# A change to a kernel

A Trainium2 kernel in Tile for eight cores. Each change is traced through the code before it is run; then its result is given, and at the end why.

## The inputs

From the reference program:

~~~python
kernel_name = 'mk_metaformer_d2_conv_nchw1024_r4_6d2b71'
~~~

The reference program's inputs, by name, type and shape, before any split over the cores:

~~~text
x: bfloat16 [16, 256, 16, 16]
L0_conv_conv_w: bfloat16 [8, 8]
L0_conv_conv_b: bfloat16 [8]
L0_conv_gn_w: bfloat16 [8]
L0_conv_gn_b: bfloat16 [8]
L0_ffn_gate_w: bfloat16 [8, 256]
L0_ffn_w1: bfloat16 [8, 512, 256]
L0_ffn_w2: bfloat16 [8, 256, 512]
L0_ffn_w3: bfloat16 [8, 512, 256]
L1_conv_weight: bfloat16 [256, 256]
L1_conv_bias: bfloat16 [256, 1]
L1_ffn_gate_w: bfloat16 [256, 8]
L1_ffn_gate_b: bfloat16 [8]
L1_ffn_w1: bfloat16 [8, 256, 1024]
L1_ffn_b1: bfloat16 [8, 1024]
L1_ffn_w2: bfloat16 [8, 1024, 256]
L1_ffn_b2: bfloat16 [8, 256]
~~~

## The kernel

This version passes the check below. Parts that the changes do not touch are left out, as marked.

~~~python
import heapq
from concourse import mybir
import concourse.bass as bass
from concourse.dve_ops import TENSOR_MUL_SAT
from concourse.kernels.custom_comms.mesh import tile_mesh_allgather_device
BF = mybir.dt.bfloat16
F32 = mybir.dt.float32
F16 = mybir.dt.float16
U32 = mybir.dt.uint32
I32 = mybir.dt.int32
AF = mybir.ActivationFunctionType
OP = mybir.AluOpType
AX = mybir.AxisListType
ET = mybir.EngineType
E = 8
BIG = 3.0e38
HOP = 0.16
SLACK = 0.6
LAG = 0.5
def input_shard_spec():
    return {"x": (("core_a", "core_b", "hbm"), None, None, None)}
def kernel(tc, ins, outs):
    nc = tc.nc
    PS = bass.MemoryType.PSUM
    with (
        tc.tile_pool(name="const", bufs=1) as cp,
        tc.tile_pool(name="work", bufs=1) as wp,
        tc.tile_pool(name="small0", bufs=1) as s0,
        tc.tile_pool(name="small1", bufs=1) as s1,
        tc.tile_pool(name="psum", bufs=1, space=PS) as pp,
    ):
        Kernel(tc, nc, ins, outs[0], cp, wp, (s0, s1), pp).run()
class Kernel:
    def __init__(self, tc, nc, ins, out, cp, wp, sps, pp):
        self.tc, self.nc, self.ins, self.out = tc, nc, ins, out
        self.cp, self.wp, self.sps, self.pp = cp, wp, sps, pp
        self.yrn = 0
        self.done = {}
# ... lines 39 to 45 stand in the diff
    def ps(self, shape, dt=F32):
        return self.bank(shape, dt, f"m{self.b}")
    def w(self, shape, dt, name, tag=None, bufs=1):
        return self.wp.tile(shape, dt, name=f"{name}{self.b}", tag=f"{tag or name}{self.b}", bufs=bufs)
    def weave(self, streams):
        heap, free, waiting = [], {}, {}
        done = self.done
        n = 0
        for start, b, g in streams:
            heapq.heappush(heap, (start + LAG * b, n, b, g, start))
            n += 1
        while heap:
            _, i, b, g, t = heapq.heappop(heap)
            if g in waiting:
                if any(c not in done for c in waiting[g]):
                    heapq.heappush(heap, (t + 0.1 + LAG * b, i, b, g, t + 0.1))
                    continue
                t = max([t] + [done[c] for c in waiting.pop(g)])
            self.image(b)
            try:
                y = next(g)
            except StopIteration:
                done[g] = t
# ... lines 69 to 75 stand in the diff
                waiting[g] = y[1:]
            else:
                start = max(t, free.get(y[0], 0.0))
                free[y[0]] = start + y[1]
                t = start + y[1] + (SLACK if g in self.sides else HOP) if len(y) == 2 else t + y[2]
            heapq.heappush(heap, (t + LAG * b, i, b, g, t))
    def loads(self):
        nc, cp, ins = self.nc, self.cp, self.ins
        nc.scalar.preload_act_table(AF.Silu)
        x_d = ins["x"]
        self.xin = []
        for b in range(2):
            self.image(b)
            self.xin.append(self.w([128, 2, 2, 256], BF, "xin", tag="yTp"))
            nc.sync.dma_start_transpose(out=self.xin[b][:, 0], in_=x_d[b].rearrange("c h w -> c (h w)"))
        self.image(0)
# ... lines 92 to 96 left out
        self.cb_row = cp.tile([1, 256], BF, name="cb_row")
        self.b1_n = cp.tile([128, 1024], BF, name="b1_n")
        self.b2_n = cp.tile([128, 256], BF, name="b2_n")
# ... lines 100 to 110 left out
        self.w1t = cp.tile([128, 2, E, 512], BF, name="w1t", tag="w1t")
        self.w3t = cp.tile([128, 2, E, 512], BF, name="w3t")
        self.w2t = cp.tile([128, 4, E, 256], BF, name="w2t")
        self.cwt = cp.tile([128, 2, 256], BF, name="cwt")
        self.u1 = cp.tile([128, E, 2, 1024], BF, name="u1")
        self.u2 = cp.tile([128, E, 8, 256], BF, name="u2")
# ... lines 117 to 121 left out
        nc.sync.dma_start(out=self.cb_row[:], in_=ins["L1_conv_bias"].rearrange("c o -> o c"))
        nc.vector.memset(self.b1_n[:], 0.0)
        nc.vector.memset(self.b2_n[:], 0.0)
        nc.sync.dma_start(out=self.b1_n[0:8], in_=ins["L1_ffn_b1"][:, :])
        nc.sync.dma_start(out=self.b2_n[0:8], in_=ins["L1_ffn_b2"][:, :])
        for q in range(4):
            s = slice(2 * q, 2 * q + 2)
            nc.sync.dma_start(out=self.u1[:, s], in_=ins["L1_ffn_w1"][s].rearrange("e (k p) f -> p e k f", p=128))
            nc.sync.dma_start(out=self.u2[:, s], in_=ins["L1_ffn_w2"][s].rearrange("e (k p) f -> p e k f", p=128))
    def constants(self):
        nc, cp = self.nc, self.cp
        g, v = nc.gpsimd, nc.vector
        one_f = self.one_f = cp.tile([128, 128], F32, name="one_f")
        v.memset(one_f[:], 1.0)
        idf = self.idf = cp.tile([128, 128], F32, name="idf")
        g.affine_select(out=idf[:], in_=one_f[:], pattern=[[-1, 128]], compare_op=OP.is_equal, fill=0.0, base=0, channel_multiplier=1)
        bdf = self.bdf = cp.tile([128, 16, 8], F32, name="bdf")
        g.affine_select(out=bdf[:], in_=one_f[:].rearrange("p (g c) -> p g c", c=8), pattern=[[-8, 16], [0, 8]], compare_op=OP.is_ge, fill=0.0, base=0, channel_multiplier=1)
        g.affine_select(out=bdf[:], in_=bdf[:], pattern=[[8, 16], [0, 8]], compare_op=OP.is_ge, fill=0.0, base=7, channel_multiplier=-1)
        self.bdm = bdf[:].rearrange("p g c -> p (g c)")
        self.negh = cp.tile([128, 4], F32, name="negh")
        v.memset(self.negh[:], -0.5)
# ... lines 144 to 151 stand in the diff
        v.memset(self.pool_s[:], 0.0)
    def constants_dve(self):
        nc, cp, v, idf = self.nc, self.cp, self.nc.vector, self.idf
        idb = self.idb = cp.tile([128, 128], BF, name="idb")
        v.tensor_copy(idb[:], idf[:])
        for t in range(2):
            v.reduce_sum(self.pool_s[:, t, t * 8:t * 8 + 8], idf[:].rearrange("p (q w) -> p q w", w=16), axis=AX.X)
            v.reduce_sum(self.pool_s[:, t, 16:32], idf[:].rearrange("p (q w) -> p w q", w=16), axis=AX.X)
        v.tensor_scalar_mul(self.pool_s[:], self.pool_s[:], 1.0 / 16.0)
        self.rep = cp.tile([8, 16, 8], BF, name="rep")
        v.tensor_copy(self.rep[:], idb[0:8, 0:8].unsqueeze(1).to_broadcast([8, 16, 8]))
    def constants_conv(self):
        nc, cp = self.nc, self.cp
        v = nc.vector
        rp_ps = self.bank([128, 512], F32, "m1")
# ... lines 167 to 170 left out
        v.tensor_mul(self.wbd[:], self.bdf[:], prm[:, 0:8].unsqueeze(1).to_broadcast([128, 16, 8]))
# ... lines 172 to 178 left out
        nc, cp, prm = self.nc, self.cp, self.prm
# ... lines 180 to 204 left out
    def constants_pool(self):
        nc, cp = self.nc, self.cp
        g = nc.gpsimd
        self.iota8 = cp.tile([128, 8], F32, name="iota8")
        g.iota(self.iota8[:], pattern=[[1, 8]], base=0, channel_multiplier=0, allow_small_or_imprecise_dtypes=True)
        self.iota1 = cp.tile([128, 512], F16, name="iota1")
        g.iota(self.iota1[:], pattern=[[1, 512]], base=1, channel_multiplier=0, allow_small_or_imprecise_dtypes=True)
        self.upper = cp.tile([128, 128], BF, name="upper")
        g.affine_select(out=self.upper[:], in_=self.onebb[:], pattern=[[1, 128]], compare_op=OP.is_ge, fill=0.0, base=0, channel_multiplier=-1)
    def constants_gate(self):
        nc, cp = self.nc, self.cp
        v = nc.vector
        gc = self.gc = cp.tile([128, 2, 2, 8], F32, name="gc")
        gp = self.bank([128, 1024], BF, "xg")
        for k in range(2):
            nc.tensor.transpose(gp[:, k * 8:k * 8 + 8], self.gate0_n[:, k * 128:(k + 1) * 128], self.idb[0:8, 0:8])
        v.tensor_copy(gc[:, 1], self.gate1_b[:])
        v.tensor_copy(gc[:, 0].rearrange("p k e -> p (k e)"), gp[:, 0:16])
        sg = self.bank([128, 512], F32, "xg")
        for k in range(2):
            nc.tensor.matmul(sg[:, 0:16], lhsT=self.one_f[:], rhs=gc[:, :, k], start=(k == 0), stop=(k == 1))
        nc.tensor.matmul(sg[:, 16:24], lhsT=self.onebb[0:1, :], rhs=self.gb_row[:], start=True, stop=True)
        yield
        for k in range(2):
            v.scalar_tensor_tensor(out=gc[:, :, k], in0=sg[:, 0:16].rearrange("p (l e) -> p l e", l=2), scalar=-1.0 / 256.0, in1=gc[:, :, k], op0=OP.mult, op1=OP.add)
# ... lines 230 to 235 stand in the diff
        nc.scalar.activation(t[:], src, AF.Tanh, scale=0.5, bias=bias)
        d = self.sp.tile(shape, F32, name=tag + "d")
        nc.vector.tensor_scalar(out=d[:], in0=t[:], scalar1=-1.0, scalar2=1.0, op0=OP.mult, op1=OP.add)
        nc.vector.reciprocal(d[:], d[:])
        nc.vector.scalar_tensor_tensor(out=dst, in0=t[:], scalar=1.0, in1=d[:], op0=OP.add, op1=OP.mult)
    def stats(self, mv, src, n):
        st = self.sp.tile([128, 4, 6], F32, name="st")
        for t in range(n):
            self.nc.vector.bn_stats(st[:, t], src[:, t])
        for t in range(n):
            self.nc.vector.bn_aggr(mv[:, t, 0:2], st[:, t])
    def rstd_dve(self, mv, nm, eps):
        v = self.nc.vector
        v.tensor_scalar_add(mv[:, :, 1], mv[:, :, 1], eps)
        v.tensor_scalar_mul(nm, mv[:, :, 0], -1.0)
    def rstd_pool(self, mv, nm):
        g = self.nc.gpsimd
        g.tensor_tensor(out=mv[:, :, 1], in0=mv[:, :, 1], in1=self.negh[:, 0:2], op=OP.pow)
        g.tensor_mul(mv[:, :, 2], nm, mv[:, :, 1])
    def norm_act(self, dst, src, mv):
        self.nc.scalar.activation(dst, src, AF.Identity, bias=mv[:, 2:3], scale=mv[:, 1:2])
    def norm_dve(self, dst, src, mv):
        self.nc.vector.tensor_scalar(out=dst, in0=src, scalar1=mv[:, 1:2], scalar2=mv[:, 2:3], op0=OP.mult, op1=OP.add)
    def transposes(self, tp, src, ident, ks=(0, 1)):
        for k in ks:
            for t in range(2):
                self.nc.tensor.transpose(tp[:, k, t * 128:(t + 1) * 128], src[:, t, k * 128:(k + 1) * 128], ident[:])
    def conv0(self):
        nc, sp, cp, pp_ = self.nc, self.sp, self.cp, self.pp
        v, g, a, T = nc.vector, nc.gpsimd, nc.scalar, nc.tensor
        xk = [self.xin[b][:, 0] for b in range(2)]
        mv0, nm = sp.tile([128, 4, 3], F32, name="mv0"), sp.tile([128, 4], F32, name="nm0")
# ... lines 268 to 284 left out
        xp = [self.bank([128, 4, 256], F32, "cv", "hg"[b]) for b in range(2)]
# ... lines 286 to 309 left out
        u0, u1 = gts[0][0], gts[1][0]
# ... lines 311 to 333 left out
        A, Bc, rs = (sp.tile([128, 2, 4], F32, name=n) for n in ("A", "Bc", "rs"))
        st = sp.tile([128, 4, 6], F32, name="st")
# ... lines 336 to 362 left out
        yp = self.bank([128, 512], F32, "y")
        T.transpose(yp[0:4, 0:128], ym[:], self.idf[:])
        bw = [self.wp.tile([128, 4, 128], F32, name=f"bw{r}", tag=f"bw{r}") for r in range(2)]
# ... lines 366 to 370 left out
        yr, yb = sp.tile([4, 16], F32, name="yrm"), sp.tile([4, 16, 8], F32, name="yb")
# ... lines 372 to 396 left out
        x1T = [self.wp.tile([128, 2, 256], F32, name=f"x1T{b}") for b in range(2)]
# ... lines 398 to 409 left out
    def warm(self, n, tag):
        junk = self.bank([128, 512], F32, "warm", tag)
        for _ in range(n):
            self.nc.tensor.matmul(junk[:], lhsT=self.idb[:], rhs=self.w1t[:, 0, 0], start=True, stop=True)
    def front(self):
        nc = self.nc
        x1p, x1T = self.conv0()
        mv = self.sp.tile([128, 4, 3], F32, name="mvf")
        nm = self.sp.tile([128, 4], F32, name="nm0")
        xh = [self.wp.tile([128, 2, 256], BF, name=f"xh{b}") for b in range(2)]
        acc = [self.wp.tile([128, 2, 256], F32, name=f"acc{b}") for b in range(2)]
        lp = self.logits(0, x1T)
        self.warm(2, "h")
        for b in range(2):
            m = mv[:, 2 * b:2 * b + 2]
            n = nm[:, 2 * b:2 * b + 2]
            self.stats(m, x1p[b], 2)
            self.rstd_dve(m, n, 1e-5)
            self.rstd_pool(m, n)
        r = self.choose(0, lp, mv, 2)
        for t in range(2):
            self.norm_act(xh[0][:, t], x1p[0][:, t], mv[:, t])
        self.warm(2, "h")
        self.positions(r)
        for b in range(2):
# ... lines 435 to 473 stand in the diff
        yield from self.load(1, b, r)
# ... lines 475 to 482 stand in the diff
            for t in range(2):
                for k in range(2):
                    o = (2 * b + t) * 8
                    self.nc.tensor.matmul(lp[:, o:o + 8], lhsT=x[:, k, t * 128:(t + 1) * 128], rhs=self.gc[:, l, k], start=(k == 0), stop=(k == 1))
        return lp
    def choose(self, l, lp, mv, nb):
        nc, sp = self.nc, self.sp
        v, n = nc.vector, 2 * nb
        lg = sp.tile([128, n, 8], F32, name=f"lg{nb}")
        if l == 0:
            v.tensor_copy(lg[:].rearrange("p t e -> p (t e)"), lp[:, 0:8 * n])
        else:
            for t in range(n):
                v.scalar_tensor_tensor(out=lg[:, t], in0=lp[:, t * 8:t * 8 + 8], scalar=mv[:, t, 1:2], in1=self.gateb[:], op0=OP.mult, op1=OP.add)
        mx = sp.tile([128, n, 8], F32, name=f"mx{nb}")
        ix = sp.tile([128, n, 8], U32, name=f"ix{nb}")
# ... lines 499 to 502 left out
        oh = sp.tile([128, n, 2, 8], F32, name=f"oh{nb}")
        v.tensor_tensor(out=oh[:], in0=self.iota8[:].unsqueeze(1).unsqueeze(1).to_broadcast([128, n, 2, 8]), in1=ix[:, :, 0:2].unsqueeze(3).to_broadcast([128, n, 2, 8]), op=OP.is_equal)
        mk = sp.tile([128, n, 8], BF, name=f"mk{nb}")
        v.tensor_add(mk[:], oh[:, :, 0], oh[:, :, 1])
        rp = self.bank([128, 512], F32, "y") if l == 0 else self.ps([128, 512])
        for b in range(nb):
            o, m0, m1 = 24 * b, mk[:, 2 * b], mk[:, 2 * b + 1]
            nc.tensor.matmul(rp[:, o + 16:o + 24], lhsT=self.onebb[:], rhs=m0, start=True, stop=False)
            nc.tensor.matmul(rp[:, o + 16:o + 24], lhsT=self.onebb[:], rhs=m1, start=False, stop=True)
            nc.tensor.matmul(rp[:, o:o + 8], lhsT=self.upper[:], rhs=m0, start=True, stop=True)
            nc.tensor.matmul(rp[:, o + 8:o + 16], lhsT=self.onebb[:], rhs=m0, start=True, stop=False)
            nc.tensor.matmul(rp[:, o + 8:o + 16], lhsT=self.upper[:], rhs=m1, start=False, stop=True)
        return {"l": l, "nb": nb, "mx": mx, "oh": oh, "mk": mk, "rp": rp, "mv": mv, "pe": [], "pwT": []}
    def positions(self, r):
        nc, sp = self.nc, self.sp
        v, nb, rp = nc.vector, r["nb"], r["rp"]
# ... lines 519 to 530 stand in the diff
            v.tensor_tensor_scan(cs[:, b], self.one_f[:, 0:8], cn[:, b], 0.0, op0=OP.mult, op1=OP.add)
        v.tensor_sub(cs[:], cs[:], cn[:])
        v.tensor_copy(co[:], cs[0:1])
        gpe = sp.tile([128, nb, 2, 8], F32, name=f"gpe{nb}")
        v.tensor_add(gpe[:], rk, cs[:].unsqueeze(2).to_broadcast([128, nb, 2, 8]))
        r.update(ci=ci, co=co, lpos=lpos, gpe=gpe)
    def build(self, r, b, e, sd):
        i = b if r["nb"] == 2 else 0
        for t in range(2):
            o, src = r["pe"][i][:, t, e], self.iota1[:, 0:256]
            if sd is not None:
                o, src = o.shape_from_register(sd), src.shape_from_register(sd)
            self.nc.vector.tensor_scalar(out=o, in0=src, scalar1=r["lpos"][:, i, t, e:e + 1], scalar2=None, op0=OP.is_equal)
    def weights(self, r, b):
        nc, sp = self.nc, self.sp
        v, nb, l = nc.vector, r["nb"], r["l"]
        n = 2 * nb
        i = b if nb == 2 else 0
        if i == 0:
            mx, mv = r["mx"], r["mv"]
            gpo = sp.tile([128, n, 2], F32, name=f"gpo{nb}")
# ... lines 552 to 568 left out
            yield "V", 0.25
            v.scalar_tensor_tensor(out=ex[:], in0=t[:], scalar=1.0, in1=d[:], op0=OP.add, op1=OP.mult)
            yield "V", 0.1
            se = sp.tile([128, n], F32, name=f"se{nb}")
            v.reduce_sum(se[:], ex[:], axis=AX.X)
            if l == 0:
                s2 = sp.tile([128, n], F32, name="s2")
                v.tensor_add(s2[:], ex[:, :, 0], ex[:, :, 1])
                v.scalar_tensor_tensor(out=se[:], in0=se[:], scalar=1e-8, in1=s2[:], op0=OP.mult, op1=OP.add)
                yield "V", 0.3
            yield "V", 0.1
            v.reciprocal(se[:], se[:])
            pr = sp.tile([128, n, 2], F32, name=f"pr{nb}")
            yield "V", 0.1
            v.tensor_mul(pr[:], ex[:, :, 0:2], se[:].unsqueeze(2).to_broadcast([128, n, 2]))
            yield "V", 0.1
            r.update(gpo=gpo, pr=pr)
        gpo, pr = r["gpo"], r["pr"]
        for t in range(2):
            pw = self.wp.tile([128, 2, 512], BF, name="pw", bufs=2)
            q = 2 * i + t
# ... lines 590 to 596 stand in the diff
            nc.scalar.copy(r["pwT"][i][:, :, t * 128:(t + 1) * 128], tp[:])
# ... lines 598 to 707 stand in the diff
                yield "P", 0.15
                yield "A", 0.16, 0.0
            if e + 2 < E:
                self.build(r, b, e + 2, V.shape_register(8 * b + e + 2))
                yield "V", 0.3, 0.0
            up(e, 0)
            yield "P", cost[0]
# ... lines 715 to 730 stand in the diff
            tp = self.ps([128, 2, 256], BF) if half == 0 else self.bank([128, 2, 256], BF, "xg")
            for q in range(2):
                for k in range(2):
                    c = (2 * half + q) * 128
                    T.transpose(tp[:, q, k * 128:(k + 1) * 128], yTp[:, k, c:c + 128], self.idb[:])
            return tp
        down_pe(E - 1)
        yield "P", cost[1], cost[1] + 0.1
        yield "join", side
        tp = transpose(0)
        down_out(E - 1)
        S.copy(ys[:, 0:2], tp[:])
        yield "P", 0.25, 0.0
        yield "A", 0.16, 0.5
        yield "A", 0.48, 0.0
# ... lines 746 to 759 stand in the diff
        tp = transpose(1)
        S.copy(ys[:, 2], tp[:, 0])
        V.tensor_copy(ys[:, 3], tp[:, 1])
        yield "P", 0.25
        yield "A", 0.27
# ... lines 765 to 831 stand in the diff
        if not hasattr(self, "every"):
            self.every = self.cp.tile([128, 2, 2, 8, 256], BF, name="every", tag="w1t")
        tile_mesh_allgather_device(self.tc, self.every[:, b, h], mine[:, h], "R p f -> S p R f", replica_groups=[list(range(8))])
        nc.sync.dma_start(
            out=self.out.rearrange("(r b) (k p) h w -> b k p r (h w)", b=2, k=2)[b, h],
            in_=self.every[:, b, h])
    def run(self):
        self.loads()
# ... lines 840 to 843 stand in the diff
~~~

## The check

Each version is built for the chip and then run in the instruction-level simulator with its race detector on. The run must end, and the outputs must be finite and agree with the reference within bounds. A version can fail by a data race, a semaphore race, a deadlock, NaN or inf, wrong values, a read of memory that it has not written, or a refusal by the build. The simulator fills memory that was never written with NaN and refuses most reads of bytes that still belong to an earlier tile. Tile gives a tile its slot at its first write; tiles of one tag take their slots in the order in which the code first writes them, while other ready work may be reordered; a deadlock over slots is found when the kernel is built.

## Change 1, to the kernel above

~~~diff
--- before.py
+++ after.py
@@ -39,7 +39,7 @@
         self.sides = set()
     def image(self, b):
         self.b, self.sp = b, self.sps[b]
-    BANK = {"h": 0, "g": 4096, "g0": 4096, "g1": 6144, "y": 8192, "xg": 10240, "m0": 12288, "m1": 14336}
+    BANK = {"h": 0, "h1": 2048, "g": 4096, "g1": 6144, "y": 8192, "xg": 10240, "m0": 12288, "m1": 14336}
     def bank(self, shape, dt, name, tag=None):
         tag = tag or name
         return self.pp.tile(shape, dt, name=name, tag=name + tag, offset=self.BANK[tag])
@@ -69,7 +69,8 @@
                 continue
             if y[0] == "spawn":
                 n += 1
-                heapq.heappush(heap, (t + y[2] + LAG * b, n, b, y[1], t + y[2]))
+                bb = y[3] if len(y) > 3 else b
+                heapq.heappush(heap, (t + y[2] + LAG * bb, n, bb, y[1], t + y[2]))
             elif y[0] == "mark":
                 done[y[1]] = t
             elif y[0] == "join":
@@ -144,8 +145,8 @@
         self.onebb = cp.tile([128, 128], BF, name="onebb")
         v.memset(self.onebb[:], 1.0)
         self.yr = []
-        for i in range(3):
-            t = cp.tile([128, 2, 256], BF, name=f"yr{i}")
+        for i in range(2):
+            t = cp.tile([128, 2, 512], BF, name=f"yr{i}")
             v.memset(t[:], 0.0)
             self.yr.append(t)
         self.pool_s = cp.tile([128, 2, 32], F32, name="pool_s")
@@ -230,6 +231,19 @@
         self.gateb = cp.tile([128, 8], F32, name="gateb")
         v.tensor_copy(self.gateb[:], sg[:, 16:24])
         yield
+    def constants_mid(self):
+        nc, cp = self.nc, self.cp
+        cw = self.bank([128, 512], F32, "xx", "m0")
+        for k in range(2):
+            nc.tensor.matmul(cw[:, 0:256], lhsT=self.onebb[:], rhs=self.cwt[:, k], start=(k == 0), stop=(k == 1))
+        nc.tensor.matmul(cw[:, 256:512], lhsT=self.onebb[0:1, :], rhs=self.cb_row[:], start=True, stop=True)
+        for k in range(2):
+            nc.vector.scalar_tensor_tensor(out=self.cwt[:, k], in0=cw[:, 0:256], scalar=-1.0 / 256.0, in1=self.cwt[:, k], op0=OP.mult, op1=OP.add)
+        self.cb_bc = cp.tile([128, 256], BF, name="cb_bc")
+        nc.scalar.copy(self.cb_bc[:], cw[:, 256:512])
+        yield "P", 0.4
+        yield "V", 0.7
+        yield "A", 0.3
     def exp_nonpos(self, dst, src, shape, tag, bias=0.0):
         nc = self.nc
         t = self.sp.tile(shape, F32, name=tag)
@@ -435,39 +449,36 @@
             r["pe"].append(self.wp.tile([128, 2, E, 256], BF, name=f"pe{b}"))
             r["pwT"].append(self.wp.tile([128, 4, 256], BF, name=f"pwT{b}"))
         for e in range(2):
-            self.build(r, 0, e, None)
+            for b in range(2):
+                self.build(r, b, e, None)
         for t in range(2):
             self.norm_act(xh[1][:, t], x1p[1][:, t], mv[:, 2 + t])
         for b in range(2):
             nc.scalar.copy(acc[b][:], x1p[b][:])
-        return acc, xh, r
-    def image_stream(self, b, acc, xh, r):
-        if b == 1:
-            yield "", 0.0, 5.0
-        yield from self.load(0, b, r)
-        if b == 0:
-            side = self.weights(r, b)
-            self.sides.add(side)
-            yield "spawn", side, 1.0
-        else:
-            for e in range(2):
-                self.build(r, b, e, None)
-                yield "V", 0.4
-            yield "join", "ffn00"
-            side = self.weights(r, b)
-            self.sides.add(side)
-            yield "spawn", side, 2.0
-        op_ = yield from self.ffn(0, b, xh[b], r, side)
-        x3T, xh3, mv = yield from self.mid(b, acc[b], op_)
-        lp = self.logits(1, [x3T])
-        yield "P", 0.9
+        self.acc = acc
+        self.x1b = [self.wp.tile([128, 2, 256], BF, name=f"x1b{b}") for b in range(2)]
+        for b in range(2):
+            nc.gpsimd.tensor_copy(self.x1b[b][:], x1T[b][:])
+        return xh, r
+    def joint_stream(self, xh, r):
+        yield from self.load(0, 0, r)
+        side = self.side0(r)
+        self.sides.add(side)
+        yield "spawn", side, 1.0
+        yield from self.ffn0(xh, r, side)
+    def side0(self, r):
+        for b in range(2):
+            yield from self.weights(r, b)
+        yield from self.constants_mid()
+    def image_stream(self, b, op_, opT):
+        x3T, xh3, mv, lp = yield from self.mid(b, op_, opT)
         r = self.choose(1, lp, mv, 1)
-        yield "V", 1.6
+        yield "V", 1.0
         yield "P", 0.2
         self.positions(r)
-        yield "V", 1.2, 0.6
-        r["pe"][b:b + 1] = [self.wp.tile([128, 2, E, 256], BF, name=f"pe{b}")]
-        r["pwT"][b:b + 1] = [self.wp.tile([128, 4, 256], BF, name=f"pwT{b}")]
+        yield "V", 1.0, 0.6
+        r["pe"] = [self.wp.tile([128, 2, E, 256], BF, name=f"pe{b}")]
+        r["pwT"] = [self.wp.tile([128, 4, 256], BF, name=f"pwT{b}")]
         for e in range(2):
             self.build(r, b, e, None)
         yield "V", 0.8, 0.2
@@ -475,8 +486,8 @@
         side = self.weights(r, b)
         self.sides.add(side)
         yield "spawn", side, 1.0
-        yield "join", ("ffn01", "ffn10")[b]
-        yield from self.ffn(1, b, xh3, r, side, out=x3T)
+        yield "join", ("mid1", "ffn10")[b]
+        yield from self.ffn1(b, xh3, r, side, x3T)
     def logits(self, l, xT):
         lp = self.bank([128, 512], F32, "xg") if l == 0 else self.ps([128, 512])
         for b, x in enumerate(xT):
@@ -519,12 +530,15 @@
         n = 2 * nb
         rp4 = rp[:, 0:24 * nb].rearrange("p (b e) -> p b e", e=24)
         rk = rp4[:, :, 0:16].rearrange("p b (t e) -> p b t e", t=2)
-        ci = sp.tile([1, nb, 8], I32, name=f"ci{nb}")
+        ci = sp.tile([1, 8], I32, name=f"ci{nb}")
         co = sp.tile([1, nb, 8], I32, name=f"co{nb}")
-        v.tensor_scalar(out=ci[:], in0=rp4[0:1, :, 16:24], scalar1=1.0, scalar2=None, op0=OP.max)
         cn = sp.tile([128, nb, 8], F32, name=f"cn{nb}")
         cs = sp.tile([128, nb, 8], F32, name=f"cs{nb}")
         v.tensor_copy(cn[:], rp4[:, :, 16:24])
+        if nb == 1:
+            v.tensor_scalar(out=ci[:], in0=rp4[0:1, 0, 16:24], scalar1=1.0, scalar2=None, op0=OP.max)
+        else:
+            v.scalar_tensor_tensor(out=ci[:], in0=cn[0:1, 0], scalar=1.0, in1=cn[0:1, 1], op0=OP.max, op1=OP.max)
         lpos = sp.tile([128, nb, 2, 8], F32, name=f"lpos{nb}")
         v.tensor_mul(lpos[:], rk, r["mk"][:].rearrange("p (b t) e -> p b t e", t=2))
         for b in range(nb):
@@ -590,7 +604,7 @@
             for j in range(2):
                 v.tensor_scalar(out=pw[:, j], in0=self.iota1[:], scalar1=gpo[:, q, j:j + 1], scalar2=pr[:, q, j:j + 1], op0=OP.is_equal, op1=OP.mult)
                 yield "V", 0.33
-            tp = self.ps([128, 4, 128])
+            tp = self.bank([128, 4, 128], F32, "xx", "m0") if l == 0 else self.ps([128, 4, 128])
             for c in range(4):
                 for j in range(2):
                     nc.tensor.matmul(tp[:, c], lhsT=pw[:, j, c * 128:(c + 1) * 128], rhs=self.idb[:], start=(j == 0), stop=(j == 1))
@@ -598,110 +612,203 @@
             yield "P", 0.6
             yield "A", 0.48
     def load(self, l, b, r):
-        i = b if r["nb"] == 2 else 0
-        ci = r["ci"][0:1, i]
-        shapes = [self.load_shapes(l, b, ci, en) for en in (ET.PE, ET.Activation, ET.DVE)]
+        shapes = [self.load_shapes(l, b, r["ci"][0:1], en) for en in (ET.PE, ET.Activation, ET.DVE)]
         r["vo"] = r.get("vo", {})
-        shapes.append(self.load_offsets(r["vo"], b, r["co"][0:1, i]))
-        for g, dt in zip(shapes, (0.0, 0.0, 0.1, 0.4)):
+        for i in range(r["nb"]):
+            shapes.append(self.load_offsets(r["vo"], b + i, r["co"][0:1, i]))
+        for g, dt in zip(shapes, (0.0, 0.0, 0.1, 0.4, 0.5)):
             yield "spawn", g, dt
         yield "join", *shapes[:3]
     def load_shapes(self, l, b, ci, en):
         nc = self.nc
-        base = 8 * b
         _, c = nc.values_load_multi_w_load_instructions(ci, engines=(en,), min_val=1, max_val=256, skip_runtime_bounds_check_because="counts of 256 tokens, at least 1")
-        for h in range(2):
-            r = range(4 * h, 4 * h + 4)
-            if en == ET.DVE:
-                nc.vector.move_shape([nc.vector.shape_register(base + i) for i in r], [[(1, c[i])] for i in r])
-            elif en == ET.PE:
-                nc.tensor.move_shape([nc.tensor.shape_register(base + i) for i in r], [[(1, c[i])] for i in r])
-                if l == 1:
-                    nc.tensor.move_shape([nc.tensor.shape_register(16 + base + i) for i in r], [[(0, c[i])] for i in r])
-            else:
-                nc.scalar.move_shape([nc.scalar.shape_register(base + i) for i in r], [[(1, c[i]), (256, 2)] for i in r])
-                nc.scalar.move_shape([nc.scalar.shape_register(16 + base + i) for i in r], [[(1, c[i]), (256, 4)] for i in r])
-        yield {ET.DVE: "V", ET.PE: "P", ET.Activation: "A"}[en], {ET.DVE: 0.6, ET.PE: 0.6, ET.Activation: 1.5}[en]
+        eng = {ET.DVE: nc.vector, ET.PE: nc.tensor, ET.Activation: nc.scalar}[en]
+        sets = {
+            (0, ET.PE): {0: lambda n: [(1, n)], 8: lambda n: [(2, n)], 16: lambda n: [(1, 2 * n)]},
+            (0, ET.Activation): {16: lambda n: [(1, 2 * n), (512, 2)]},
+            (0, ET.DVE): {0: lambda n: [(1, n)], 16: lambda n: [(1, 2 * n)]},
+            (1, ET.PE): {0: lambda n: [(1, n)], 16: lambda n: [(0, n)]},
+            (1, ET.Activation): {0: lambda n: [(1, n), (256, 2)], 16: lambda n: [(1, n), (256, 4)]},
+            (1, ET.DVE): {0: lambda n: [(1, n)]},
+        }[l, en]
+        for o, shape in sets.items():
+            for h in range(2):
+                r = range(4 * h, 4 * h + 4)
+                eng.move_shape([eng.shape_register(o + 8 * b + i) for i in r], [shape(c[i]) for i in r])
+        yield {ET.DVE: "V", ET.PE: "P", ET.Activation: "A"}[en], {ET.DVE: 0.6, ET.PE: 0.6, ET.Activation: 1.0}[en]
     def load_offsets(self, vo, b, co):
         _, o = self.nc.values_load_multi_w_load_instructions(co, engines=(ET.Pool,), min_val=0, max_val=512, skip_runtime_bounds_check_because="sums of counts of 512 choices")
         vo[b] = o
         yield "G", 0.7
-    def ffn(self, l, b, xh, r, side, out=None):
+    def ffn0(self, xh, r, side):
+        nc, wp = self.nc, self.wp
+        T, S, V, G = nc.tensor, nc.scalar, nc.vector, nc.gpsimd
+        pe, pwT, vo = r["pe"], r["pwT"], r["vo"]
+        yTp = []
+        for b in range(2):
+            self.image(b)
+            yTp.append(self.w([128, 2, 768], BF, "yTp"))
+        self.image(0)
+        xgs, ups, acts, ypk = {}, {}, {}, {}
+        def gather(e):
+            xp = self.bank([128, 2, 512], F32, "xx", "m0")
+            sr, so, s2 = T.shape_register(e), T.shape_register(8 + e), S.shape_register(16 + e)
+            for k in range(2):
+                for b in range(2):
+                    for t in range(2):
+                        T.matmul(xp[:, k].rearrange("p (c b) -> p c b", b=2)[:, :, b].shape_from_register(so), lhsT=xh[b][:, t, k * 128:(k + 1) * 128], rhs=pe[b][:, t, e].shape_from_register(sr), start=(t == 0), stop=(t == 1))
+            xg = xgs[e] = wp.tile([128, 2, 512], BF, name="xgs", bufs=2)
+            S.activation(xg[:].shape_from_register(s2), xp[:].shape_from_register(s2), AF.Copy)
+        def up(e, p, which):
+            sr, s2, v2 = T.shape_register(16 + e), S.shape_register(16 + e), V.shape_register(16 + e)
+            ps = self.bank([128, 2, 512], F32, "up", "hg"[which])
+            w = (self.w1t, self.w3t)[which]
+            for f in range(2):
+                c = slice((2 * p + f) * 128, (2 * p + f + 1) * 128)
+                for k in range(2):
+                    T.matmul(ps[:, f].shape_from_register(sr), lhsT=w[:, k, e, c], rhs=xgs[e][:, k].shape_from_register(sr), start=(k == 0), stop=(k == 1))
+            if which == 0:
+                si = ups[e, p] = wp.tile([128, 2, 512], BF, name="si", bufs=3)
+                S.activation(si[:].shape_from_register(s2), ps[:].shape_from_register(s2), AF.Silu)
+            else:
+                if p == 0:
+                    acts[e] = wp.tile([128, 4, 512], BF, name="aa", tag="a1", bufs=2)
+                for f in range(2):
+                    V.custom_op(TENSOR_MUL_SAT, out=acts[e][:, 2 * p + f].shape_from_register(v2), in0=ps[:, f].shape_from_register(v2), in1=ups[e, p][:, f].shape_from_register(v2), s0=BIG, s1=-BIG)
+        def down_pe(e):
+            sr = T.shape_register(16 + e)
+            yp = ypk[e] = self.bank([128, 2, 512], F32, "yy", "y")
+            for k in range(2):
+                for f in range(4):
+                    T.matmul(yp[:, k].shape_from_register(sr), lhsT=self.w2t[:, f, e, k * 128:(k + 1) * 128], rhs=acts[e][:, f].shape_from_register(sr), start=(f == 0), stop=(f == 3))
+        def down_out(e):
+            s2 = S.shape_register(16 + e)
+            yr = self.yr[e % 2]
+            S.activation(yr[:].shape_from_register(s2), ypk.pop(e)[:].shape_from_register(s2), AF.Copy)
+            for b in range(2):
+                G.tensor_copy(yTp[b][:, :, bass.ds(vo[b][e], 256)], yr[:].rearrange("p k (c b) -> p k c b", b=2)[:, :, :, b])
+        gather(0)
+        yield "P", 0.3
+        yield "A", 0.3
+        for e in range(E):
+            up(e, 0, 0)
+            yield "P", 0.26
+            yield "A", 0.31, 0.0
+            up(e, 0, 1)
+            yield "P", 0.26, 0.26
+            yield "V", 0.45, 0.0
+            if e + 1 < E:
+                gather(e + 1)
+                yield "P", 0.27, 0.27
+                yield "A", 0.31, 0.0
+            if e + 2 < E:
+                self.build(r, 0, e + 2, V.shape_register(e + 2))
+                yield "V", 0.3, 0.0
+            up(e, 1, 0)
+            yield "P", 0.26, 0.26
+            yield "A", 0.31, 0.0
+            if e > 0:
+                down_pe(e - 1)
+                yield "P", 0.52, 0.52
+                down_out(e - 1)
+                yield "A", 0.31, 0.0
+                yield "G", 1.1, 0.0
+            up(e, 1, 1)
+            yield "P", 0.26, 0.26
+            yield "V", 0.45, 0.0
+            if e + 2 < E:
+                self.build(r, 1, e + 2, V.shape_register(e + 2))
+                yield "V", 0.3, 0.0
+        down_pe(E - 1)
+        yield "P", 0.52
+        yield "join", side
+        ys = []
+        for b in range(2):
+            self.image(b)
+            ys.append(self.w([128, 4, 256], BF, "ys", tag="tmp"))
+        def transpose(b, half):
+            tp = self.bank([128, 2, 256], BF, "tp", ("h", "h1")[b])
+            for q in range(2):
+                for k in range(2):
+                    c = (2 * half + q) * 128
+                    T.transpose(tp[:, q, k * 128:(k + 1) * 128], yTp[b][:, k, c:c + 128], self.idb[:])
+            return tp
+        ops = [[self.bank([128, 512], F32, "op", n) for n in names] for names in (("m0", "m1"), ("g", "g1"))]
+        opT = [self.bank([128, 2, 256], F32, "opT", n) for n in ("y", "xg")]
+        def scatter(b, half):
+            for t in range(2):
+                for q in (2 * half, 2 * half + 1):
+                    T.matmul(ops[b][t][:, 0:256], lhsT=pwT[b][:, q, t * 128:(t + 1) * 128], rhs=ys[b][:, q], start=(q == 0), stop=(q == 3))
+        def scatter_T(b):
+            for k in range(2):
+                for q in range(4):
+                    T.matmul(opT[b][:, k], lhsT=ys[b][:, q, k * 128:(k + 1) * 128], rhs=pwT[b][:, q], start=(q == 0), stop=(q == 3))
+        tp = [transpose(b, 0) for b in range(2)]
+        down_out(E - 1)
+        S.copy(ys[0][:, 0:2], tp[0][:])
+        V.tensor_copy(ys[1][:, 0:2], tp[1][:])
+        for b in range(2):
+            scatter(b, 0)
+        yield "P", 2.0
+        for b in range(2):
+            tp = transpose(b, 1)
+            S.copy(ys[b][:, 2], tp[:, 0])
+            V.tensor_copy(ys[b][:, 3], tp[:, 1])
+            scatter(b, 1)
+            scatter_T(b)
+            yield "P", 1.0
+            yield "spawn", self.image_stream(b, ops[b], opT[b]), 0.0, b
+    def ffn1(self, b, xh, r, side, out):
         nc, wp, pp = self.nc, self.wp, self.pp
         yTp = self.w([128, 2, 768], BF, "yTp")
         T, S, V, G = nc.tensor, nc.scalar, nc.vector, nc.gpsimd
         xgs, acts = {}, {}
-        i = b if r["nb"] == 2 else 0
-        pe, pwT = r["pe"][i], r["pwT"][i]
+        pe, pwT = r["pe"][0], r["pwT"][0]
         def gather(e):
             xp = self.bank([128, 2, 256], F32, "xg")
             sr, sa = T.shape_register(8 * b + e), S.shape_register(8 * b + e)
             for k in range(2):
                 for t in range(2):
                     T.matmul(xp[:, k].shape_from_register(sr), lhsT=xh[:, t, k * 128:(k + 1) * 128], rhs=pe[:, t, e].shape_from_register(sr), start=(t == 0), stop=(t == 1))
-            xg = xgs[e] = wp.tile([128, 2, 256], BF, name="xgs", bufs=3)
+            xg = xgs[e] = wp.tile([128, 2, 256], BF, name="xgs1", tag="xgs", bufs=2)
             S.activation(xg[:].shape_from_register(sa), xp[:].shape_from_register(sa), AF.Copy)
         def bias(dst, w, e):
             sr, sr0 = T.shape_register(8 * b + e), T.shape_register(16 + 8 * b + e)
             T.matmul(dst.shape_from_register(sr), lhsT=w, rhs=self.idb[:, e:e + 1].to_broadcast([128, 256]).shape_from_register(sr0), start=False, stop=True)
         def up(e, half):
-            sr, s4, sd = T.shape_register(8 * b + e), S.shape_register(16 + 8 * b + e), V.shape_register(8 * b + e)
-            split = l == 0 and half == 1
-            if split:
-                ps = [self.bank([128, 2, 256], F32, f"g{i}") for i in range(2)]
-            elif half == 1:
-                ps = self.bank([128, 4, 256], F32, "g")
-            else:
-                ps = self.bank([128, 4, 256], F32, "h")
+            sr, s4 = T.shape_register(8 * b + e), S.shape_register(16 + 8 * b + e)
+            ps = self.bank([128, 4, 256], F32, "hg"[half])
             for f in range(4):
-                c = slice(f * 128, (f + 1) * 128)
-                o = ps[f // 2][:, f % 2] if split else ps[:, f]
+                c = slice(half * 512 + f * 128, half * 512 + (f + 1) * 128)
                 for k in range(2):
-                    if l == 0:
-                        w = (self.w1t, self.w3t)[half][:, k, e, c]
-                    else:
-                        w = self.u1[:, e, k, half * 512 + f * 128:half * 512 + (f + 1) * 128]
-                    T.matmul(o.shape_from_register(sr), lhsT=w, rhs=xgs[e][:, k].shape_from_register(sr), start=(k == 0), stop=(l == 0 and k == 1))
-                if l == 1:
-                    bias(o, self.b1_n[:, half * 512 + f * 128:half * 512 + (f + 1) * 128], e)
-            if l == 1:
-                if half == 0:
-                    acts[e] = wp.tile([128, 8, 256], BF, name="a1", bufs=2)
-                S.activation(acts[e][:, 4 * half:4 * half + 4].shape_from_register(s4), ps[:].shape_from_register(s4), AF.Silu)
-            elif half == 0:
-                acts[e] = wp.tile([128, 4, 256], BF, name="si", bufs=2)
-                S.activation(acts[e][:].shape_from_register(s4), ps[:].shape_from_register(s4), AF.Silu)
-            else:
-                a = wp.tile([128, 4, 256], BF, name="aa", tag="a1", bufs=2)
-                for f in range(4):
-                    V.custom_op(TENSOR_MUL_SAT, out=a[:, f].shape_from_register(sd), in0=ps[f // 2][:, f % 2].shape_from_register(sd), in1=acts[e][:, f].shape_from_register(sd), s0=BIG, s1=-BIG)
-                acts[e] = a
+                    T.matmul(ps[:, f].shape_from_register(sr), lhsT=self.u1[:, e, k, c], rhs=xgs[e][:, k].shape_from_register(sr), start=(k == 0), stop=False)
+                bias(ps[:, f], self.b1_n[:, c], e)
+            if half == 0:
+                acts[e] = wp.tile([128, 8, 256], BF, name="a1", bufs=2)
+            S.activation(acts[e][:, 4 * half:4 * half + 4].shape_from_register(s4), ps[:].shape_from_register(s4), AF.Silu)
         ypk = {}
         def down_pe(e):
             sr = T.shape_register(8 * b + e)
             yp = ypk[e] = self.bank([128, 2, 256], F32, "y")
-            nf = 4 if l == 0 else 8
             a = acts.pop(e)
             for k in range(2):
                 c = slice(k * 128, (k + 1) * 128)
-                for f in range(nf):
-                    w = self.w2t[:, f, e, c] if l == 0 else self.u2[:, e, f, c]
-                    T.matmul(yp[:, k].shape_from_register(sr), lhsT=w, rhs=a[:, f].shape_from_register(sr), start=(f == 0), stop=(l == 0 and f == nf - 1))
-                if l == 1:
-                    bias(yp[:, k], self.b2_n[:, c], e)
+                for f in range(8):
+                    T.matmul(yp[:, k].shape_from_register(sr), lhsT=self.u2[:, e, f, c], rhs=a[:, f].shape_from_register(sr), start=(f == 0), stop=False)
+                bias(yp[:, k], self.b2_n[:, c], e)
         def down_out(e):
             sa = S.shape_register(8 * b + e)
-            yr = self.yr[self.yrn % 3]
+            yr = self.yr[self.yrn % 2][:, self.yrn // 2 % 2].rearrange("p (k c) -> p k c", k=2)
             self.yrn += 1
-            S.activation(yr[:].shape_from_register(sa), ypk.pop(e)[:].shape_from_register(sa), AF.Copy)
-            G.tensor_copy(yTp[:, :, bass.ds(r["vo"][b][e], 256)], yr[:])
+            S.activation(yr.shape_from_register(sa), ypk.pop(e)[:].shape_from_register(sa), AF.Copy)
+            G.tensor_copy(yTp[:, :, bass.ds(r["vo"][b][e], 256)], yr)
         def down(e):
             down_pe(e)
             down_out(e)
         gather(0)
         yield "P", 0.15
         yield "A", 0.16
-        cost = (0.3, 0.3) if l == 0 else (0.42, 0.62)
+        cost = (0.42, 0.62)
         for e in range(E):
             if e + 1 < E:
                 gather(e + 1)
@@ -715,16 +822,13 @@
             yield "A", 0.28, 0.0
             up(e, 1)
             yield "P", cost[0]
-            if l == 0:
-                yield "V", 0.6, 0.0
-            else:
-                yield "A", 0.28, 0.0
+            yield "A", 0.28, 0.0
             if e > 0:
                 down(e - 1)
                 yield "P", cost[1]
                 yield "A", 0.16, 0.0
                 yield "G", 0.6, 0.0
-        yield "mark", f"ffn{l}{b}"
+        yield "mark", f"ffn1{b}"
         yield "", 0.0, 0.3
         ys = self.w([128, 4, 256], BF, "ys", tag="tmp")
         def transpose(half):
@@ -746,14 +850,11 @@
         yield "G", 0.6
         op_ = [self.ps([128, 2, 256]), None]
         op_[1] = self.bank([128, 2, 256], F32, "y")
-        mine = self.w([128, 2, 256], BF, "mine", tag="xhT") if l == 1 else None
+        mine = self.w([128, 2, 256], BF, "mine", tag="xhT")
         def scatter(h, half):
             c = slice(h * 128, (h + 1) * 128)
             for q in (2 * half, 2 * half + 1):
-                if l == 1:
-                    T.matmul(op_[h][:, 0], lhsT=ys[:, q, c], rhs=pwT[:, q], start=(q == 0), stop=(q == 3))
-                else:
-                    T.matmul(op_[h][:, 0], lhsT=pwT[:, q, c], rhs=ys[:, q], start=(q == 0), stop=(q == 3))
+                T.matmul(op_[h][:, 0], lhsT=ys[:, q, c], rhs=pwT[:, q], start=(q == 0), stop=(q == 3))
         for h in range(2):
             scatter(h, 0)
         yield "P", 0.53, 0.0
@@ -765,67 +866,64 @@
         for h in range(2):
             scatter(h, 1)
             yield "P", 0.27, 0.27
-            if l == 1:
-                self.finish(b, h, mine, out, op_[h][:, 0])
-                yield "V", 0.34, 0.0
-        return [o[:, 0] for o in op_]
-    def mid(self, b, acc, op_):
+            self.finish(b, h, mine, out, op_[h][:, 0])
+            yield "V", 0.34, 0.0
+    def mid(self, b, op_, opT):
         nc = self.nc
-        v = nc.vector
+        v, g = nc.vector, nc.gpsimd
+        acc = self.acc[b]
         mv = self.sp.tile([128, 2, 3], F32, name="mv", bufs=2)
         nm = self.sp.tile([128, 2], F32, name="nm")
-        def add_stats(dst, src, ps):
+        def stats(mv, src, eps):
             st = self.sp.tile([128, 4, 6], F32, name="st")
             for t in range(2):
-                v.tensor_add(dst[:, t], src[:, t], ps[t])
-                yield "V", 0.34
-            for t in range(2):
-                v.bn_stats(st[:, t], dst[:, t])
+                v.bn_stats(st[:, t], src[:, t])
                 yield "V", 0.34, 0.34
             for t in range(2):
                 v.bn_aggr(mv[:, t, 0:2], st[:, t])
-            yield "V", 0.3, 0.4
-        def finish_stats(eps):
             self.rstd_dve(mv, nm[:], eps)
-            yield "V", 0.15
-            self.rstd_pool(mv, nm[:])
-            yield "G", 0.85
-        def normalize(dst, src):
-            for t in range(2):
-                self.norm_act(dst[:, t], src[:, t], mv[:, t])
-                yield "A", 0.45, 0.45 if t == 0 else 0.45 + HOP
-        yield from add_stats(acc, acc, op_)
-        yield from finish_stats(1e-6)
-        xh2 = self.w([128, 2, 256], BF, "xh")
-        yield from normalize(xh2, acc)
-        xh2T = self.w([128, 2, 256], BF, "xhT")
-        tp = self.ps([128, 2, 256], BF)
-        self.transposes(tp, xh2, self.idb)
-        yield "P", 0.25
-        nc.scalar.copy(xh2T[:, 0], tp[:, 0])
-        yield "A", 0.27, 0.0
-        v.tensor_copy(xh2T[:, 1], tp[:, 1])
-        yield "V", 0.2
-        cvp = self.ps([128, 2, 256])
-        acc3 = self.w([128, 2, 256], F32, "acc3")
-        for t in range(2):
-            for k in range(2):
-                nc.tensor.matmul(cvp[:, t], lhsT=xh2T[:, k, t * 128:(t + 1) * 128], rhs=self.cwt[:, k], start=(k == 0), stop=False)
-            nc.tensor.matmul(cvp[:, t], lhsT=self.onebb[0:1, :], rhs=self.cb_row[:], start=False, stop=True)
-            yield "P", 0.4, 0.4
-        yield "", 0.0, HOP
+            yield "V", 0.4, 0.45
+        o2T = self.w([128, 2, 256], BF, "o2T", tag="xhT")
+        for k in range(2):
+            nc.scalar.copy(o2T[:, k], opT[:, k])
+            yield "A", 0.27, 0.0
+        for t in range(2):
+            v.tensor_add(acc[:, t], acc[:, t], op_[t][:, 0:256])
+            yield "V", 0.34, 0.34
+        accb = self.w([128, 2, 256], F32, "accb", tag="bw")
+        g.tensor_add(accb[:], acc[:], self.cb_bc[:].unsqueeze(1).to_broadcast([128, 2, 256]))
+        yield "G", 1.1, 0.0
+        cvp = self.bank([128, 2, 256], F32, "cvp", ("h", "h1")[b])
+        for t in range(2):
+            for k in range(4):
+                x = (self.x1b[b], o2T)[k // 2]
+                nc.tensor.matmul(cvp[:, t], lhsT=x[:, k % 2, t * 128:(t + 1) * 128], rhs=self.cwt[:, k % 2], start=(k == 0), stop=(k == 3))
+        yield "P", 0.9, 0.0
+        yield from stats(mv, acc, 1e-6)
+        g.tensor_tensor(out=mv[:, :, 1], in0=mv[:, :, 1], in1=self.negh[:, 0:2], op=OP.pow)
+        yield "G", 0.7
+        acc3 = self.w([128, 2, 256], F32, "acc3", tag="acc")
+        for t in range(2):
+            v.scalar_tensor_tensor(out=acc3[:, t], in0=cvp[:, t], scalar=mv[:, t, 1:2], in1=accb[:, t], op0=OP.mult, op1=OP.add)
+            yield "V", 0.34, 0.34
         mv = self.sp.tile([128, 2, 3], F32, name="mv", bufs=2)
-        yield from add_stats(acc3, acc, (cvp[:, 0], cvp[:, 1]))
-        x3T = self.w([128, 2, 256], F32, "x3T", tag="x1T")
+        yield from stats(mv, acc3, 1e-5)
+        self.rstd_pool(mv, nm[:])
+        yield "G", 0.85, 0.0
         tp = self.ps([128, 2, 256], F32)
         self.transposes(tp, acc3, self.idf)
         yield "P", 0.6, 0.0
-        yield from finish_stats(1e-5)
+        x3T = self.w([128, 2, 256], F32, "x3T", tag="x1T")
         nc.scalar.copy(x3T[:], tp[:])
-        yield "A", 0.48, 0.0
+        yield "A", 0.48
+        lp = self.logits(1, [x3T])
+        yield "P", 0.6
+        yield "mark", f"mid{b}"
         xh3 = self.w([128, 2, 256], BF, "xh")
-        yield from normalize(xh3, acc3)
-        return x3T, xh3, mv
+        for t in range(2):
+            self.norm_act(xh3[:, t], acc3[:, t], mv[:, t])
+            yield "A", 0.45, 0.0
+        return x3T, xh3, mv, lp
     def finish(self, b, h, mine, x3T, op_):
         nc = self.nc
         nc.vector.tensor_add(mine[:, h], x3T[:, h], op_)
@@ -840,4 +938,4 @@
         self.constants()
         with self.tc.manual_schedule(engines={ET.PE, ET.Activation, ET.DVE, ET.Pool}):
             state = self.front()
-            self.weave([(0.0, 0, self.image_stream(0, *state)), (1.0, 1, self.image_stream(1, *state))])
+            self.weave([(0.0, 0, self.joint_stream(*state))])
~~~

### Trace

1. Hunks in order.
 - BANK: `h1` at 2048 added, `g0` dropped.
 - weave: a spawn may carry an image number.
 - yr: two [128,2,512] tiles in place of three [128,2,256].
 - constants_mid: centres `cwt` and makes `cb_bc`, through PSUM tag `xx` on m0.
 - front: builds both images' first two `pe`, adds `x1b`, returns xh and r.
 - joint_stream, side0, image_stream: layer 0 handles both images together.
 - positions: `ci` is a maximum over both images.
 - weights: the layer 0 bank becomes `xx`.
 - load: new register sets.
 - ffn0: new. ffn1: layer 1 only, with `xgs` at 2 slots and halves of yr.
 - mid: uses `opT`, `x1b` and centred weights; new tag sharing. run: one stream.

2. PSUM sizes. `xx` [128,2,512] F32 is 4096 B at 12288..16384. `up` covers 0..4096 for h and 4096..8192 for g. `yy` covers 8192..12288. All stay within 16 KiB and do not overlap. Is `g0` still asked for? Its printed user was `f"g{i}"` in the old ffn, now deleted. The omitted conv lines cannot be checked.

3. gather. Per k, the output is one 2 KiB bank with image b on every second column, through register 8+e = (2,n). For b=0, t=0 starts and t=1 adds. Then b=1 starts. By the Trainium skill's PSUM page, `first_mm` clears bits over the bank but not data. Image 0's sum is already complete, so it survives. All 2n columns are written, and the activation reads (1,2n),(512,2): no unwritten element is read.

4. Joint count. `ci` = max(c0, 1, c1), shape [1,8], which fits `r["ci"][0:1]`. An image with fewer tokens has all-zero `pe` columns up to n, because iota1 never equals its lpos there. Early experts are built at full width 256. Later ones are built through V register e+2 = (1,n), and the gather reads n.

5. Registers. Layer 0 sets PE 0-7, 8-15, 16-23; ACT 16-23; DVE 0-7, 16-23. Layer 1 for image 1 overwrites PE 8-15, and for image 0 overwrites 0-7 and 16-23. Could a layer 0 user come later? `load(1,...)` is reached only in image_stream, spawned after `down_out(E - 1)`. Each engine's stream is traced in that order, so this closes.

6. Offsets. `load` joins only `shapes[:3]`; are `vo[0]` and `vo[1]` set in time? They start 0.4 and 0.5 after load, while the shape generators end no earlier than 0.6. First use is `down_out(0)` in trip e=1. They are set.

7. ffn0 trips.
 - e=0: up(0,0,0), up(0,0,1) allocates aa0, gather(1), up(0,1,0), up(0,1,1).
 - e=1: aa1 is allocated; after up(1,1,0), down_pe(0) reads aa0 and down_out(0) writes yr[0].
 - e=2: aa2 needs aa0's slot, whose last reader was in e=1.
 - e=7: no gather; down_pe(6).

 `xgs` with 2 slots: gather(e+1) comes while xgs[e] is live and xgs[e-1] is finished. `si` is consumed at the next up. `yy` is read by down_out before the next down_pe. No slot waits on a later instruction.

8. `xx` is shared by gather, weights and constants_mid. Each writes the tile and issues its readers without a yield between: in weights `nc.scalar.copy(r["pwT"]...` follows the matmuls directly. No interleaving splits a tile's life.

9. down_out copies 256 columns per image from a 512-wide yr, reading beyond 2n. Those bytes are the memset zeros or old finite values. The next expert overwrites the surplus at its exact offset, and after expert 7 the surplus lies beyond 512. The largest write ends at 512+256=768, inside yTp. `transpose(b, 0)` precedes `down_out(7)`: count 7 is at most 256 and the sum is 512, so its offset is at least 256 and columns 0:256 are already final.

10. Tail banks. tp sits on h and h1 (1024 B each), ops on m0, m1, g, g1, opT on y and xg. opT follows down_out(7), which empties yy. The split accumulation q=0,1 then q=2,3 has each op bank to itself, so no other start clears its bits. opT's two k groups run one after the other in one bank. Shapes: lhsT ys [128,128] with rhs pwT [128,256] gives [128,256].

11. Does image 0 trample image 1 meanwhile? mid(0) uses h for cvp and m0 for transposes and logits. Image 1's tp is h1, its ops g and g1, its opT xg. ops[0][1] on m1 is read by mid(0)'s adds; image 1 first touches m1 in mid after its own adds, statistics and conv, having been spawned at least 1.0 later. ffn1(0) takes h (covering h1), g, xg and y only after `join "mid1"`, marked after image 1's cvp, ops and opT have been read. Image 1 still waits for `ffn10`, which `f"ffn1{b}"` marks. No cycle appears.

12. mid's arithmetic. constants_mid subtracts colsum/256 from each cwt row, so (x1+o2)·W' equals (x−mean)·W; multiplying by rstd and adding acc plus bias gives the old acc3. Both cw groups finish before reading. The ACT and DVE reads share one bank of one tile; such pairs are serialised. The `join side` in ffn0 puts cwt and cb_bc writes before any cvp matmul.

13. Tag sharing. acc3 takes acc's slot: acc's last readers are the accb add on Pool and bn_stats, both traced before acc3's first write. accb takes bw, finished in conv0. o2T takes xhT before `mine`. x3T takes x1T, read earlier by logits and the x1b copy. xh3 takes xh after the gathers. None is read later.

14. Legality. `g.tensor_add` and the yTp copies touch SBUF only. `v.tensor_add(acc, acc, op_)` and the acc3 instruction have one PSUM input each. constants_mid's DVE instruction has one PSUM input. Each matmul output is at most 512 columns in one bank. `self.acc` and `self.x1b` are set in front before the stream starts.

15. Layer 1 yr: `self.yr[yrn % 2][:, yrn // 2 % 2]` is [128,512], viewed as [128,2,256]; four rotating halves, all once memset. mv column 2 is unwritten in the first half of mid but unread; in the second, rstd_pool writes it before norm_act.

16. Space. yr +1024, x1b +2048, xgs +1024, si +2048, cb_bc +512, acc3 −4096: about +2.5 KiB per partition. The total cannot be formed with lines omitted.

17. Weighing. No certain fault was met. The riskiest new access is image 0's layer 1 use of h, g, xg and y beside image 1's open tiles, closed by `yield "join", ("mid1", "ffn10")[b]`. Remaining doubt lies in omitted bank users and the total space. The forecast is a pass.

Verdict before the run: it passes the check (chance of passing: 77 in 100).

### Result

The version passed the check.

## Why change 1 passed

A near version deadlocked:

~~~text
concourse.bass_interp.DeadlockException: Deadlock detected!
Tile accb0_1288 (needed by I-1289, InstTensorTensor from kernel.py::895) is waiting for a slot of tag 'bw0' of pool 'work' (bufs=1); all of that tag's slots are held by accb0_1262.
Tile nm_1277 (needed by I-1305, InstTensorScalarPtr from kernel.py::263) is waiting for a slot of tag 'nm' (without tag= or offset=, a tile's tag is its name) of pool 'small0' (bufs=1); all of that tag's slots are held by nm_1256.
If the tiles on a line above must be live at the same time, raise bufs= for their tag or give some of them another tag.
[cut]
~~~

From that version to this one (the hunks that bear on the fault; 7 others are left out):

~~~diff
--- before.py
+++ after.py
@@ -70,5 +70,6 @@
             if y[0] == "spawn":
                 n += 1
-                heapq.heappush(heap, (t + y[2] + LAG * b, n, b, y[1], t + y[2]))
+                bb = y[3] if len(y) > 3 else b
+                heapq.heappush(heap, (t + y[2] + LAG * bb, n, bb, y[1], t + y[2]))
             elif y[0] == "mark":
                 done[y[1]] = t
@@ -759,5 +758,5 @@
             scatter_T(b)
             yield "P", 1.0
-            yield "spawn", self.image_stream(b, ops[b], opT[b]), 0.0
+            yield "spawn", self.image_stream(b, ops[b], opT[b]), 0.0, b
     def ffn1(self, b, xh, r, side, out):
         nc, wp, pp = self.nc, self.wp, self.pp
~~~

The riskiest place is the point where one stream becomes two. `joint_stream` enters `weave` with image number 0, and `weave` calls `self.image(b)` before every `next(g)`. That call sets `self.b`, the suffix on names and tags in `w`, and `self.sp`, the small pool. Image 1's stream therefore needs its own number, which comes from `yield "spawn", self.image_stream(b, ops[b], opT[b]), 0.0, b` and `bb = y[3] if len(y) > 3 else b`.

The near version pushed the parent's `b`, which is 0, for both children. The message shows it: both `accb0_1288` and `accb0_1262` carry suffix 0 and use tag `bw0`, and both `nm` tiles are in `small0`. These tags have one slot. While image 0's `accb` and `nm` were still held, image 1 asked for the same slots. Likely its waiting instructions stood ahead of image 0's remaining readers in the order `manual_schedule` fixes; the printed part does not name that pair. With `bb`, image 1 uses `bw1` and `small1`.

The rule, a live tile keeps its slot and one tag shares `bufs` slots, is in the message and in Tile's tag rule. Seven other hunks differ between the two versions; they are not printed and the message is cut, so what they change is not judged here.

On a chip. No chip run of this version is shown, and a pass in the simulator leaves that open.

The trace in hindsight. The forecast was right. Recounted: the growth in step 16 is 1024+2048+1024+2048+512−4096 = 2560 bytes, and step 15's index gives four halves.

The trace came only partly to the deciding place. Step 1 lists "a spawn may carry an image number", but no later step follows it into `self.image(b)`. Step 13 tests tag reuse within one image, and step 11 separates the images by PSUM bank and join; both presuppose distinct image numbers. The named riskiest access, the `join` on `mid1`, is a real guard, but not the one the near version lacked.

The pass settles for the simulator the doubts about omitted bank users (step 2) and total space (step 16), which rested on left-out lines.

To carry over. When one generator that runs under a single image number spawns per-image generators, check which number the scheduler restores before each resume, since it chooses the tile tags and pools. Two interleaved streams under one number that use the same one-slot tags compete for them.
